# A change to a kernel

A Trainium2 kernel in raw Bass. Each change is traced through the code before it is run; then its result is given, and at the end why.

## The inputs

From the reference program:

~~~python
kernel_name = 'mk_adaln_ffn_d2_seqx_r8_3b3c16'
~~~

The reference program's inputs, by name, type and shape:

~~~text
x: float32 [32, 32, 256]
itok_B_0_7: int32 [32]
L0_cond_weights: float32 [8, 32, 32]
L0_ffn_Wr: float32 [8, 256]
L0_ffn_Wg: float32 [8, 176, 256]
L0_ffn_Wu: float32 [8, 176, 256]
L0_ffn_Wd: float32 [8, 256, 176]
L1_cond_Wg: float32 [256, 1024]
L1_cond_Wu: float32 [256, 1024]
L1_cond_Wd: float32 [1024, 256]
L1_cond_Ag: float32 [8, 256, 16]
L1_cond_Bg: float32 [8, 16, 1024]
L1_cond_Au: float32 [8, 256, 16]
L1_cond_Bu: float32 [8, 16, 1024]
L1_cond_Ad: float32 [8, 1024, 16]
L1_cond_Bd: float32 [8, 16, 256]
L1_ffn_router_w: float32 [16, 256]
L1_ffn_w_gate: float32 [16, 256, 176]
L1_ffn_w_up: float32 [16, 256, 176]
L1_ffn_w_down: float32 [16, 176, 256]
L1_ffn_sh_gate: float32 [256, 704]
L1_ffn_sh_up: float32 [256, 704]
L1_ffn_sh_down: float32 [704, 256]
L1_ffn_sh_gate_w: float32 [256, 1]
~~~

## The kernel

This version passes the check below. Parts that the changes do not touch are left out, as marked.

~~~python
from contextlib import ExitStack
import numpy as np
import concourse.bass as bass
from concourse import mybir
F32 = mybir.dt.float32
F32R = mybir.dt.float32r
BF16 = mybir.dt.bfloat16
I32 = mybir.dt.int32
U32 = mybir.dt.uint32
ALU = mybir.AluOpType
ACT = mybir.ActivationFunctionType
AX_X = mybir.AxisListType.X
P = 128
H = 256
KH = H // P
B, S = 32, 32
N = B * S
NT = N // P
HALF = N // 2
BG = P // S
# ... lines 21 to 24 left out
CAP = max(1, int(1.25 * (N * 2 / E0)))
ED = 2
ES = E0 - ED
PAIR_SLOTS = 2 * CAP
PAIR_TILES = PAIR_SLOTS // P
SHARED_AT = CAP // P
OWN = CAP - SHARED_AT * P
# ... lines 32 to 35 left out
E1, K1 = 16, 4
# ... lines 37 to 43 left out
SLOT_TILES = N * K1 // P + E1 - 1
RING = 4
# ... lines 46 to 51 left out
SPLIT_AT = 6
HALF_I = I_EXP // 2
GU_N = 2 * I_EXP
SLOT_COLS = SLOT_TILES + SLOT_TILES % 2
# ... lines 56 to 62 stand in the diff
WIDTH = {st: (2 * KIN[st] + MOUT[st]) * P for st in STAGES}
WMAX = max(WIDTH.values())
I_REST = I_EXP - P
REST_AT = P // 2
Q_PART = P, P, REST_AT + I_REST
Q_KW = sum(Q_PART)
# ... lines 69 to 82 left out
CS_ID, CS_TRI, CS_N = 0, P, 2 * P
# ... lines 84 to 88 left out
CT_TOK = CT_TILE + SLOT_COLS
CT_DUMP = CT_TOK + NT * K1
# ... lines 91 to 93 left out
CT_N = CT_DUMP0 + Q_TILES
# ... lines 95 to 100 left out
def build(nc, d):
    with ExitStack() as ctx:
        def sb(name, shape, dt=F32):
            return ctx.enter_context(nc.sbuf_tensor(name, shape, dt))
        def sem(name):
            return ctx.enter_context(nc.semaphore(name))
        cst = sb("cst", [P, CS_N])
# ... lines 108 to 112 left out
        cst1 = sb("cst1", [P, CT_N])
        def sb_under(name, shape, dt):
            with nc.sbuf_tensor(name, shape, dt) as store:
                return store
        w1_raw = sb_under("w1_raw", [P, E1 * GU_N], F32)
        w1_lo = sb("w1_lo", [P, E1 * GU_N], F32R)
        w1_raw1 = sb_under("w1_raw1", [P, E1 * GU_N], F32)
        w1_raw1_b = sb_under("w1_raw1_b", [P, 2 * E1 * GU_N], BF16)
        w1_lo1 = sb("w1_lo1", [P, E1 * GU_N], F32R)
        w1_hi1_f = sb_under("w1_hi1_f", [P, E1 * GU_N], F32)
# ... lines 123 to 126 left out
        w1_dn = sb("w1_dn", [P, E1 * 2 * H])
        def carve(store, sizes):
            at, parts_of = 0, []
            for n in sizes:
                parts_of.append(store[:, at:at + n])
                at += n
            return parts_of
# ... lines 134 to 145 left out
        w1_hi_f = sb_under("w1_hi_f", [P, E1 * GU_N], F32)
# ... lines 147 to 176 left out
        r_lg, r_ex = (v.rearrange("p (t e) -> p t e", t=NT) for v in carve(r_lg_ex, [NT * (E1 + 1 + K1)] * 2))
        r_w = sb("r_w", [P, NT, K1])
        r_logit = sb("r_logit", [P, NT, LOGIT1])
        r_sum = sb("r_sum", [P, NT])
        r_rec = sb("r_rec", [P, NT])
# ... lines 182 to 187 stand in the diff
        comb = sb("comb", [P, NT, ED])
        sg = sb("sg", [P, NT])
        sg_b = sb("sg_b", [P, N])
        q_siluA, q_siluC, q_single = carve(sg_b, [CAP, CAP, H])
        q_out2 = [(q_out_rows[:, i * 2 * H:(i + 1) * 2 * H]) for i in range(4)]
        q_out1 = [w1_dn[:, X_TOK_AT - H:X_TOK_AT], q_single]
# ... lines 194 to 202 left out
        slot_i = sb("slot_i", [P, K1, NT], I32)
        place_i = sb("place_i", [P, 2, K1, NT], I32)
# ... lines 205 to 207 left out
        planes = sb("planes", [P, K1, NT], BF16)
        got = sb("got", [P, SLOT_TILES])
        own_f = sb("own_f", [1, SLOT_TILES])
        own = sb("own", [1, SLOT_TILES], I32)
# ... lines 212 to 217 stand in the diff
        w_raw = [sb(f"w_raw{i}", [P, WMAX]) for i in range(2)]
        w_hi = [sb(f"w_hi{i}", [P, WMAX], F32R) for i in range(2)]
        w_lo = [sb(f"w_lo{i}", [P, WMAX], F32R) for i in range(2)]
        silu = [sb(f"silu{i}", [P, HALF]) for i in range(2)]
        hid = [sb(f"hid{i}", [P, HALF]) for i in range(2)]
        hid_parts = sb_under("hid_parts", [P, 4 * HALF], F32)
        hid_hi = [sb(f"hid_hi{i}", [P, HALF], F32R) for i in range(2)]
        hid_lo = [sb(f"hid_lo{i}", [P, HALF], F32R) for i in range(2)]
# ... lines 226 to 240 left out
        oh_tile0, oh_val0 = carve(w1_raw1_b, [K0 * NT * Q_COLS, 2 * K0 * NT * Q_COLS])
        oh_tile0 = oh_tile0.rearrange("p (c k t) -> p c k t", k=K0, t=NT)
        oh_val0 = oh_val0.rearrange("p (j c k t) -> p j c k t", j=2, k=K0, t=NT)
        xgT_hi, xgT_lo = (carve(xgT[:, i * 2 * H:(i + 1) * 2 * H], [H] * 2) for i in range(2))
        t_silu = [silu[i][:, 0:I_EXP] for i in range(2)]
        t_hid = [hid[i][:, q * I_EXP:(q + 1) * I_EXP] for q in range(2) for i in range(2)]
        t_hidT = [sb(f"t_hidT{i}", [HALF_I, 2, P])[:] for i in range(2)]
        t_hidT += [silu[i][0:HALF_I, I_EXP:I_EXP + 2 * P].rearrange("p (k n) -> p k n", k=2) for i in range(2)]
        t_out = [w_raw[i][:, q * H:(q + 1) * H] for i, q in ((0, 1), (1, 0), (1, 1), (0, 0))]
# ... lines 250 to 261 stand in the diff
        GU = [[bank(f"gu{s}{j}") for j in range(2)] for s in range(2)]
        HA = GU[1]
        logit_ps, rank_ps, slot0_ps = GU[1][0], GU[1][1], Y[1][1][:, 0:2 * Q_COLS]
        row_ps = [Y[0][0], Y[1][0], Y[0][1], Y[1][1]]
        q_gu_ps = [GU[0][0][:, 0:CAP], GU[0][1][:, 0:CAP], GU[1][0][:, 0:CAP]]
# ... lines 267 to 270 left out
        at = np.cumsum([0, NT * LOGIT1, NT * E1, E1, ROUTE_N])
# ... lines 272 to 284 left out
        s_in = {k: sem("in_" + k) for k in ("cst", "idx", "small", "wsub", "xtok0", "xtok1", "xT", "cst0", "cst1", "routers", "idx_t")}
# ... lines 286 to 301 left out
        s_bt, s_bc = sem("base_turned"), sem("base_in_sbuf")
# ... lines 303 to 307 left out
        t_hT, t_hTs = sem("tile_hid_turned"), sem("tile_hid_sbuf")
        t_dn, t_put = sem("tile_down"), sem("tile_out_ready")
        s_y = [sem(f"choice_rows_written{j}") for j in range(RING)]
        s_fin, s_fadd = [sem(f"choices_landed{t}") for t in range(NT)], [sem(f"choices_added{t}") for t in range(NT)]
# ... lines 312 to 316 left out
        s_silu, s_prod, s_h = sem("silu_done"), sem("prod_done"), sem("hid_done")
# ... lines 318 to 323 left out
        s_cb16 = sem("consts_ready")
        s_logit, s_lgc, s_rlg, s_exp = sem("logits_done"), sem("logits_read"), sem("shifted_ready"), sem("exp_done")
        s_oh, s_rank = sem("onehot_ready"), sem("rank_done")
# ... lines 327 to 333 stand in the diff
        IN_BEFORE = [16 * (PAIR_TILES - SHARED_AT - 1 if q % 2 else SHARED_AT + 1) for q in range(ES)] + [0] * (XG - ES)
# ... lines 335 to 344 stand in the diff
            return (q_raw[0], q_hi[0], q_lo[0]) if c == ED else (w_raw[c % 2], w_hi[c % 2], w_lo[c % 2])
        def dense_hid(n, s):
            return prod[n] if n < 2 * ED else hid[s]
        def parts_of(c, s):
            if c != ED:
                return hid_hi[s], hid_lo[s]
            return (q_hi[1][:, 0:HALF], q_lo[1][:, 0:HALF]) if s == 0 else rest_parts
        def hid_place(n):
            return {2 * ED - 1: 2 * ED, 2 * ED: 2 * ED - 1}.get(n, n)
        def expert_cols(q):
            at = q % 2 * OWN
# ... lines 356 to 397 left out
        def _(sp):
# ... lines 399 to 424 left out
            sp.dma_start(cst1[:], d["cst1"]).then_inc(s_in["cst1"], 16)
# ... lines 426 to 429 left out
            sp.dma_start(d["y_k"][0:N * K0].rearrange("(p r) h -> p r h", p=P),
                         zeros.unsqueeze(1).broadcast_to([P, N * K0 // P, H])).then_inc(s_cleared, 16)
# ... lines 432 to 445 left out
            for t in range(NT):
                sp.dma_start(q_y[t], d["y_k"][0:N * K0].rearrange("(n k) h -> n k h", k=K0)[t * P:(t + 1) * P]
                             ).then_inc(s_fin[t], 16)
# ... lines 449 to 451 left out
            def w1_piece(k):
                n = W1_EXP * GU_N
                sp.dma_start(w1_raw[:, k * n:(k + 1) * n], d["w1_gu"][:, k * n:(k + 1) * n]).then_inc(s_w1[k], 16)
                at = E1 * GU_N + k * n
                sp.dma_start(w1_raw1[:, k * n:(k + 1) * n], d["w1_gu"][:, at:at + n]).then_inc(s_w1[k], 16)
# ... lines 457 to 471 left out
            def w1_dn_piece(k):
                w = slice(*(e * 2 * H for e in WD_EXPERTS[k]))
                sp.dma_start(w1_dn[0:HALF_I, w], d["w1_dn"][:, w]).then_inc(s_w1d, 16)
            w1_dn_piece(0)
            sp.wait_ge(s_slot, 2)
            w1_dn_piece(1)
            c, par = C0[SH] + 5, (C0[SH] + 5) % 2
# ... lines 479 to 491 stand in the diff
        def _(pool):
            nc.gpsimd.memset(zeros, 0.0).then_inc(s_zero, 1)
            def low(st, c, par):
                for rounded, split, w in ((s_whi, s_wg, gu_cols(st)), (s_whd, s_w, dn_cols(st))):
                    pool.wait_ge(rounded, c + 1)
                    nc.gpsimd.tensor_tensor(w_lo[par][:, w], w_raw[par][:, w], w_hi[par][:, w].bitcast(F32),
                                            ALU.subtract).then_inc(split, 1)
# ... lines 499 to 501 left out
            pool.wait_ge(s_in["cst1"], 16)
            nc.gpsimd.tensor_copy(row_e[:], cst1[:, CT_ROW:CT_ROW + P].unsqueeze(2).broadcast_to([P, P, NT])).then_inc(s_ct, 1)
            nc.gpsimd.tensor_copy(tile_e[:], cst1[:, CT_TILE:CT_TILE + SLOT_COLS].unsqueeze(2).broadcast_to([P, SLOT_COLS, NT])
                                  ).then_inc(s_ct, 1)
            nc.gpsimd.tensor_copy(planes[:].rearrange("p k t -> p (k t)"), cst1[:, CT_TOK:CT_TOK + NT * K1]).then_inc(s_ct, 1)
# ... lines 507 to 544 left out
            nc.gpsimd.tensor_tensor(small_lo[:], small, small_hi[:].bitcast(F32),
                                    ALU.subtract).then_inc(s_small, 1)
            for t in range(1, NT, 2):
                pool.wait_ge(s_fin[t], 16)
                nc.gpsimd.tensor_scalar(q_y[t][:, 0], q_y[t][:, 0], r_w[:, t, 0:1], None, ALU.mult).then_inc(q_wp, 1)
            def w1_low(q):
                pool.wait_ge(s_w1h, q + 1)
                w = split_cols(q)
                nc.gpsimd.tensor_tensor(w1_lo[:, w], w1_raw[:, w], w1_hi[:, w].bitcast(F32),
                                        ALU.subtract).then_inc(s_w1l, 1)
            def gu1_low(q):
                pool.wait_ge(s_gu1h, q + 1)
                w = split_cols(q)
                nc.gpsimd.tensor_tensor(w1_lo1[:, w], w1_raw1[:, w], w1_hi1[:, w].bitcast(F32),
                                        ALU.subtract).then_inc(s_gu1l, 1)
# ... lines 560 to 574 left out
            def scatter(i, j):
                pool.wait_ge(t_put, i + 1)
                nc.gpsimd.indirect_dma_start(d["y_k"], bass.IndirectOffsetOnAxis(ap=put[:, i:i + 1], axis=0), t_out[j], None
                                             ).then_inc(s_y[j], 16)
# ... lines 579 to 587 left out
                pool.wait_ge(s_u, 2 * (C0[SH] + 2) + q + 1)
                for i in range(3 * q + 3, 3 * q + 6):
                    gather(i, i)
            for i in range(15, AHEAD):
# ... lines 592 to 597 stand in the diff
            def round_gate_up(st, c, par):
                act.wait_ge(s_raw[par], 8 * (c - par) + 16)
                if c == C0[COND]:
                    act.wait_ge(s_d, hid_place(2 * c - 3) + 1)
# ... lines 602 to 604 left out
                A.activation(w_hi[par][:, w], w_raw[par][:, w], ACT.Copy).then_inc(s_whi, 1)
            def round_down(st, c, par):
                wait_pos(act, s_d, 2 * c - 2)
                w = dn_cols(st)
                A.activation(w_hi[par][:, w], w_raw[par][:, w], ACT.Copy).then_inc(s_whd, 1)
# ... lines 610 to 617 left out
            def hid_high(st, n, s, tail=False):
# ... lines 619 to 628 left out
                A.activation(out[rows(tail)], src[rows(tail)], ACT.Copy).then_inc(s_hh, 1)
# ... lines 630 to 643 left out
            for s in range(2):
                act.wait_ge(s_xc, s + 1)
                for m in range(KH):
                    A.activation(act_f[:, m, half(s)], Y[m][s][:], ACT.Copy).then_inc(s_actf, 1)
            for s in range(2):
                for m in range(KH):
                    act.wait_ge(s_actf, s * KH + m + 1)
                    A.activation(act_hi[:, m, half(s)], act_f[:, m, half(s)], ACT.Copy).then_inc(s_acth, 1)
            for b in range(4):
                act.wait_ge(s_x0t, b + 1)
                A.activation(x_rows[:, 2 * b:2 * b + 2].rearrange("p t h -> p (t h)"), row_ps[b][:], ACT.Copy).then_inc(s_x0c, 1)
# ... lines 655 to 715 left out
            for w, rounded in ((gu_cols(L0), s_whi), (dn_cols(L0), s_whd)):
                A.activation(hi[:, w], q_raw[0][:, w], ACT.Copy).then_inc(rounded, 1)
# ... lines 718 to 725 left out
            for s in range(2):
                for m in range(KH):
                    act.wait_ge(s_x1, s * KH + m + 1)
                    A.activation(act_hi[:, m, half(s)], xT[:, m, half(s)], ACT.Copy).then_inc(s_acth, 1)
            for s in range(2):
                for j in range(2):
                    act.wait_ge(s_lam, 2 * s + j + 1)
                    A.activation(la_hi[:, j, half(s)], la[:, j, half(s)], ACT.Copy).then_inc(s_lah, 1)
            def w1_high(q):
                act.wait_ge(s_w1[q], W1_BEFORE[q] + 32)
                w = split_cols(q)
                A.activation(w1_hi[:, w], w1_raw[:, w], ACT.Copy).then_inc(s_w1h, 1)
            def gu1_high(w):
                A.activation(w1_hi1[:, w], w1_raw1[:, w], ACT.Copy).then_inc(s_gu1h, 1)
# ... lines 740 to 745 left out
            for s in range(2):
                act.wait_ge(s_lam, 4 + s + 1)
                A.activation(la_hi[:, 0, half(s)], la[:, 0, half(s)], ACT.Copy).then_inc(s_lah, 1)
            for s in range(2):
                act.wait_ge(s_bd, s + 1)
                for m in range(KH):
                    A.activation(act_f[:, m, half(s)], Y[m][s][:], ACT.Copy).then_inc(s_actf, 1)
            c = C0[SH]
            def turned(b):
                act.wait_ge(s_x2t, b + 1)
                A.activation(x_tok[:, 2 * b:2 * b + 2].rearrange("p t h -> p (t h)"), turn_ps[:],
                             ACT.Copy).then_inc(s_x2c, 1)
            def turned_in(i):
# ... lines 759 to 761 left out
                A.activation(xgT_hi[i % 2], xgT_ps(i), ACT.Copy).then_inc(t_xh, 1)
# ... lines 763 to 767 left out
            def gate_spread(s):
                act.wait_ge(s_sgp, s + 1)
                A.activation(sg_b[:, half(s)], turn_ps[:], ACT.Copy).then_inc(s_sgb, 1)
            def sized(f, k):
                f(SH, c + k, (c + k) % 2)
# ... lines 773 to 779 stand in the diff
            shared(1, 0, lambda: turned(3))
            sized(round_down, 2)
            shared(1, 1)
# ... lines 783 to 796 left out
            def step(i, j):
# ... lines 798 to 804 left out
                if 2 <= i < 4:
                    s = i - 2
                    act.wait_ge(s_bt, s + 1)
                    for b in range(2):
                        A.activation(base(s * NT // 2 + 2 * b, 2), Y[b][s][:], ACT.Copy).then_inc(s_bc, 1)
                if i == 2:
# ... lines 811 to 813 left out
                    A.activation(w_hi[par][:, tail_cols], w_raw[par][:, tail_cols], ACT.Copy).then_inc(s_whi, 1)
            run_tiles(step)
            act.wait_ge(t_hd, SLOT_TILES)
            for u in LATE:
                s, tail = u % 2, u >= 2
                if tail:
                    act.wait_ge(s_u, 2 * (c + NA) + s + 1)
                else:
# ... lines 822 to 831 stand in the diff
            def chain(ins):
                count[0] += 1
                ins.then_inc(s_chain, 1)
                dve.wait_ge(s_chain, count[0])
# ... lines 836 to 840 left out
            V.tensor_tensor(subj_oh[:], cst0[:, CI_IOTA:CI_IOTA + SUBJ].unsqueeze(1).broadcast_to([P, NT, SUBJ]),
                            idx_t[:].unsqueeze(2).broadcast_to([P, NT, SUBJ]), ALU.is_equal).then_inc(s_soh, 1)
            dve.wait_ge(s_soh, 1)
            dve.wait_ge(s_in["wsub"], 16)
            for q in range(4):
# ... lines 846 to 849 left out
                V.tensor_tensor(wblk[:, t], wsel[:, t].unsqueeze(2).broadcast_to(dim),
                                blkm.unsqueeze(1).unsqueeze(3).broadcast_to(dim), ALU.mult).then_inc(s_blk, 1)
# ... lines 852 to 854 left out
            dve.wait_ge(s_in["cst"], 16)
            V.tensor_copy(tri[:], cst[:, CS_TRI:CS_TRI + P]).then_inc(s_cb16, 1)
            V.memset(ones[:], 1.0).then_inc(s_cb16, 1)
            def act_low(s):
                for m in range(KH):
                    dve.wait_ge(s_acth, s * KH + m + 1)
                    V.tensor_tensor(act_lo[:, m, half(s)], act_f[:, m, half(s)], act_hi[:, m, half(s)].bitcast(F32),
                                    ALU.subtract).then_inc(s_actl, 1)
# ... lines 863 to 866 left out
            def product(st, n, s, out, tail=False):
# ... lines 868 to 870 left out
                V.tensor_tensor(out[rows(tail)], silu[s][rows(tail)], up[rows(tail)], ALU.mult).then_inc(s_prod, 1)
            def weigh(c, s):
                n = 2 * c + s
                dve.wait_ge(s_prod, n + 1)
                if c < ED:
                    dve.wait_ge(s_sprS, n + 1)
                    V.tensor_tensor(prod[n], prod[n], comb_b[c][:, half(s)], ALU.mult).then_inc(s_h, 1)
                    return
                dve.wait_ge(s_cb2, ED)
                V.tensor_tensor(hid[s][:], prod[s][:], comb_b2[:, half(s)], ALU.mult).then_inc(s_h, 1)
            def hid_low(n, s, tail=False):
# ... lines 882 to 886 left out
                V.tensor_tensor(lo[rows(tail)], src[rows(tail)], hi[rows(tail)].bitcast(F32), ALU.subtract).then_inc(s_hl, 1)
# ... lines 888 to 896 left out
            for t in range(NT):
                ins = V.max(r_top[:, t, :], r_gate[:, t, 0:E0])
            chain(ins)
            for t in range(NT):
                ins = V.max_index(r_idx[:, t, :], r_top[:, t, :], r_gate[:, t, 0:E0])
# ... lines 902 to 906 left out
            peak = r_top[:, :, 0:1]
# ... lines 908 to 913 left out
            for k in range(K0):
                ins = V.scalar_tensor_tensor(out=r_kept[:, k, :, 0:E0], in0=rank[:, k], scalar=float(CAP),
# ... lines 916 to 920 left out
            for k in range(K0):
                ins = V.tensor_tensor(at_slot[:, k], rank[:, k, :, ED:E0], off, ALU.add)
            ins.then_inc(s_rkr, 1)
            dve.wait_ge(s_rkr, 1)
            for k in range(K0):
                ins = V.tensor_tensor(at_slot[:, k], at_slot[:, k], r_kept[:, k, :, ED:E0], ALU.mult)
            chain(ins)
            for k in range(K0):
                ins = V.reduce_sum(slot_k[:, k], at_slot[:, k], axis=AX_X)
# ... lines 930 to 961 left out
            for k in range(K0):
                ins = V.tensor_tensor(r_oh[:, k, :, 0:E0], r_kept[:, k, :, 0:E0],
# ... lines 964 to 1000 left out
            for v in (*q_hA, *q_hC):
                ins = V.memset(v, 0.0)
# ... lines 1003 to 1029 left out
            for t in range(NT):
                dve.wait_ge(*((q_wp, t // 2 + 1) if t % 2 else (q_wa, t // 2 + 1)))
                V.scalar_tensor_tensor(out=q_y[t][:, 0], in0=q_y[t][:, 1], scalar=r_w[:, t, 1:2], in1=q_y[t][:, 0],
                                       op0=ALU.mult, op1=ALU.add).then_inc(q_sum, 1)
            dve.wait_ge(s_in["xT"], 16)
            for s in range(2):
                dve.wait_ge(s_y0, s + 1)
                for m in range(KH):
                    V.tensor_tensor(xT[:, m, half(s)], xT[:, m, half(s)], Y[m][s][:], ALU.add).then_inc(s_x1, 1)
                for m in range(KH):
                    dve.wait_ge(s_acth, 4 + s * KH + m + 1)
                    V.tensor_tensor(act_lo[:, m, half(s)], xT[:, m, half(s)], act_hi[:, m, half(s)].bitcast(F32),
                                    ALU.subtract).then_inc(s_actl, 1)
            dve.wait_ge(s_cb16, 3)
            def keep_adapter(j, s, ps):
                mask = lmask[:, s * B // 2:(s + 1) * B // 2].unsqueeze(2).broadcast_to([P, B // 2, S])
                V.tensor_tensor(la[:, j, half(s)].rearrange("p (b t) -> p b t", t=S),
                                ps[:].rearrange("p (b t) -> p b t", t=S), mask, ALU.mult).then_inc(s_lam, 1)
            def lora_low(j, s, done):
                dve.wait_ge(s_lah, done)
                V.tensor_tensor(la_lo[:, j, half(s)], la[:, j, half(s)], la_hi[:, j, half(s)].bitcast(F32),
                                ALU.subtract).then_inc(s_lal, 1)
# ... lines 1052 to 1064 left out
            for s in range(2):
# ... lines 1066 to 1068 left out
                for m in range(KH):
                    dve.wait_ge(s_acth, 8 + s * KH + m + 1)
                    V.tensor_tensor(act_lo[:, m, half(s)], act_f[:, m, half(s)], act_hi[:, m, half(s)].bitcast(F32),
                                    ALU.subtract).then_inc(s_actl, 1)
# ... lines 1073 to 1077 left out
            def weights_low(k, w, rounded, split):
                par = (c + k) % 2
                dve.wait_ge(rounded, c + k + 1)
                dve.wait_ge(split, c + k)
                V.tensor_tensor(w_lo[par][:, w], w_raw[par][:, w], w_hi[par][:, w].bitcast(F32),
                                ALU.subtract).then_inc(split, 1)
            def gate_up_low(k):
# ... lines 1085 to 1090 stand in the diff
                ins = V.max(r_top[:, t, :], r_logit[:, t, 0:E1])
            chain(ins)
# ... lines 1093 to 1099 stand in the diff
                                  r_idf[:, :, 0:K1].rearrange("p t k -> p k t").unsqueeze(3).broadcast_to(dim), ALU.is_equal))
            chain(V.tensor_tensor(r_kept[:, 0:2], r_oh[:, 0:2], r_oh[:, 2:4], ALU.add))
# ... lines 1102 to 1110 stand in the diff
            chain(V.tensor_tensor(r_thr[:], count_ps.unsqueeze(2).broadcast_to(dim),
                                  cst1[:, CT_THR:CT_THR + NT].unsqueeze(1).broadcast_to(dim), ALU.is_gt))
            chain(V.reduce_sum(tiles[:], r_thr[:], axis=AX_X))
            chain(V.tensor_tensor(r_cmp[:], tiles[:].unsqueeze(1).broadcast_to([P, E1, E1]),
                                  cst1[:, CT_LT:CT_LT + E1 * E1].rearrange("p (e f) -> p e f", e=E1), ALU.mult))
            chain(V.reduce_sum(ahead[:], r_cmp[:], axis=AX_X))
            V.tensor_tensor(upto[:], ahead[:], tiles[:], ALU.add)
            chain(V.tensor_scalar(first[:], ahead[:], float(P), -1.0, ALU.mult, ALU.add))
# ... lines 1119 to 1135 left out
            def slot_values(h):
# ... lines 1137 to 1140 left out
                V.tensor_tensor(oh_val[:, 1, :, ks], oh_tile[:, :, ks], planes[:, ks].unsqueeze(1).broadcast_to(dim),
                                ALU.mult).then_inc(s_ohs, 1)
# ... lines 1143 to 1148 left out
            shared_low(1, 0)
            slot_values(1)
            dve.wait_ge(s_exp, 2)
            V.tensor_scalar(r_max[:], r_ex[:, :, E1], 1.0, None, ALU.add)
# ... lines 1153 to 1159 stand in the diff
            chain(V.tensor_tensor(r_w[:], r_w[:], r_rec[:].unsqueeze(2).broadcast_to([P, NT, K1]), ALU.mult))
            shared_prod(1, 1)
            dve.wait_ge(s_slot, 2)
            chain(V.reduce_sum(got[:], slot_ps.rearrange("p (j c) -> p c j", j=2)[:, 0:SLOT_TILES], axis=AX_X))
            chain(V.tensor_scalar(get_i[:], got[:], -1.0, 0.0, ALU.add, ALU.max))
            V.tensor_scalar(get[:], get_i[:], N - 1, None, ALU.bitwise_and).then_inc(t_get, 1)
            shared_low(1, 1)
# ... lines 1167 to 1173 stand in the diff
            V.tensor_tensor(own_cmp, cst1[0:1, CT_TILE:CT_TILE + SLOT_TILES].unsqueeze(2).broadcast_to(dim),
                            upto[0:1, :].unsqueeze(1).broadcast_to(dim), ALU.is_ge).then_inc(s_own, 1)
            shared_prod(2, 0)
            dve.wait_ge(s_own, 1)
            chain(V.reduce_sum(own_f[:], own_cmp, axis=AX_X))
            V.tensor_scalar(own[:], own_f[:], float(E1 - 1), None, ALU.min).then_inc(s_ids, 1)
# ... lines 1180 to 1184 left out
            def gu1_last_low(q):
                dve.wait_ge(s_gu1h, GU1_FIRST + q + 1)
                w = last_cols(q)
                V.tensor_tensor(w1_lo1[:, w], w1_raw1[:, w], w1_hi1[:, w].bitcast(F32), ALU.subtract).then_inc(s_gu1l, 1)
            def turned_low(i):
                dve.wait_ge(t_xh, i + 1)
                V.tensor_tensor(xgT_lo[i % 2], xgT_ps(i), xgT_hi[i % 2].bitcast(F32), ALU.subtract).then_inc(t_xl, 1)
# ... lines 1192 to 1200 left out
            def gate_shared(s):
                dve.wait_ge(s_sgb, 2)
                dve.wait_ge(s_d, 2 * (C0[SH] + NA) - 1 + s)
                for m in range(KH):
                    V.tensor_tensor(gated[s][m], Y[m][s][:], sg_b[:, half(s)], ALU.mult).then_inc(s_gated, 1)
            def add_x1(s):
                dve.wait_ge(s_gated, KH * (s + 1))
                for m in range(KH):
                    V.tensor_tensor(xT[:, m, half(s)], xT[:, m, half(s)], gated[s][m], ALU.add).then_inc(s_res, 1)
            def hidden(i):
# ... lines 1211 to 1213 left out
                if i >= DEPTH:
                    dve.wait_ge(t_hT, i - DEPTH + 1)
                V.tensor_tensor(t_hid[i % DEPTH], t_silu[i % 2], tile_gu(i)[:, I_EXP:GU_N], ALU.mult).then_inc(t_hd, 1)
            def output(i):
                dve.wait_ge(t_dn, i + 1)
                j = i % RING
                if i >= RING:
                    dve.wait_ge(s_y[j], Y_BEFORE[j] + 4 * (i - j))
                V.tensor_copy(t_out[j], out_ps[i % 2]).then_inc(t_put, 1)
            def turned_hidden(i):
                dve.wait_ge(t_hT, i + 1)
                if i >= DEPTH:
                    dve.wait_ge(t_dn, i - DEPTH + 1)
# ... lines 1227 to 1245 left out
            output(SLOT_TILES - 4)
            turned_hidden(SLOT_TILES - 1)
            for i in range(SLOT_TILES - 3, SLOT_TILES):
                output(i)
            def late_product(u):
                n, tail = 2 * (c + NA) + LATE.index(u), u >= 2
                dve.wait_ge(s_u, n + 1)
                dve.wait_ge(s_silu, n + 1)
# ... lines 1254 to 1290 stand in the diff
            def mm3(out, w, x, start, stop):
                T.matmul(out, w[0], x[0], start=start, stop=False)
                T.matmul(out, w[0], x[1], start=False, stop=False)
                return T.matmul(out, w[1], x[0], start=False, stop=stop)
# ... lines 1295 to 1297 left out
            A = slice(None)
# ... lines 1299 to 1319 left out
            def x_by_rows(s):
                pe.wait_ge(s_in["cst"], 16)
                for t in range(s * NT // 2, (s + 1) * NT // 2):
                    for m in range(KH):
                        at = t % 2 * H + m * P
# ... lines 1325 to 1346 left out
            def q_turn_in(q):
                p, at = q // 2 * PAIR_TILES, q % 2 * (SHARED_AT + 1)
# ... lines 1349 to 1356 left out
            def q_gate_up(q):
# ... lines 1358 to 1365 left out
                at = 0
# ... lines 1367 to 1674 left out
            def late_gate_up(s):
# ... lines 1676 to 1679 left out
                for j, done in ((0, s_g), (1, s_u)):
                    for k in range(KH):
                        off = (j * KH + k) * P
                        ins = mm3(late_ps[s][j][:], parts((w_hi[k4 % 2], w_lo[k4 % 2]), A, slice(off, off + P)),
                                  parts(ACTV, A, k, half(s)), k == 0, k == KH - 1)
                    ins.then_inc(done, 1)
            def late_tail(s):
                k5 = c + NA + 1
                pe.wait_ge(s_wg, k5 + 1)
                for k in range(KH):
                    ins = mm3(late_ps[2 + s][0][:], parts((w_hi[k5 % 2], w_lo[k5 % 2]), A, slice(k * P, (k + 1) * P)),
                              parts(ACTV, A, k, half(s)), k == 0, k == KH - 1)
                ins.then_inc(s_u, 1)
            def late_down(q, s, tail):
                par, u = (c + q) % 2, 2 * (q - NA) + s
                pe.wait_ge(s_prod, 2 * (c + NA) + LATE.index(u) + 1)
                for t in range(NT // 2):
                    ins = T.matmul(Y[t // 2][s][:, (t % 2) * H:(t % 2 + 1) * H],
                                   late_hid[u][rows(tail), t * P:(t + 1) * P], w_raw[par][rows(tail), dn_cols(SH)],
                                   start=tail and t % 2 == 0, stop=not tail and t % 2 == 1)
                ins.then_inc(s_d, 1)
            pe.wait_ge(t_hd, SLOT_TILES)
            for s in range(2):
                late_tail(s)
            for s in range(2):
                late_gate_up(s)
            pe.wait_ge(t_put, SLOT_TILES)
            for s in range(2):
# ... lines 1708 to 1719 stand in the diff
    def cols(w):
        return w.reshape(k // P, P, n, P).transpose(2, 1, 0, 3).reshape(n, P, k)
    return np.ascontiguousarray(np.concatenate([cols(gate), cols(up), down.reshape(n, P, -1)], axis=2))
def on_partitions(w):
    return w.reshape(KH, P, -1).transpose(1, 0, 2)
def kernel(**inputs):
# ... lines 1726 to 1737 left out
    for k in range(KH):
        g, u = (w[ED:, :, k * P:(k + 1) * P].transpose(0, 2, 1) for w in (g0, u0))
        at = k * Q_KW
# ... lines 1741 to 1758 left out
    w1_dn = a["L1_ffn_w_down"].reshape(E1, 2, HALF_I, H).transpose(2, 0, 1, 3).reshape(HALF_I, -1)
# ... lines 1760 to 1762 left out
    routers = np.concatenate([
        on_partitions(a["L0_ffn_Wr"].T).reshape(P, -1),
        on_partitions(np.concatenate([a["L1_ffn_router_w"].T, a["L1_ffn_sh_gate_w"], np.zeros((H, 1), np.float32)],
                                     axis=1)).reshape(P, -1)], axis=1)
    cst = np.zeros((P, CS_N), np.float32)
    cst[:, CS_ID:CS_ID + P] = np.eye(P)
    cst[:, CS_TRI:CS_TRI + P] = np.triu(np.ones((P, P)))
    cst0 = np.zeros((P, CI_N), np.float32)
    cst0[:, CI_IOTA:CI_IOTA + E1] = np.arange(E1)
    cst0[np.arange(P), CI_BLK + np.arange(P) // S] = 1
    cst0[:, CI_AD] = np.arange(P) // RANK
    cst1 = np.zeros((P, CT_N), np.float32)
    cst1[:, CT_LT:CT_LT + E1 * E1] = np.tril(np.ones((E1, E1)), -1).reshape(-1)
    cst1[:, CT_THR:CT_THR + NT] = P * np.arange(NT)
    cst1[:, CT_ROW:CT_ROW + P] = np.arange(P)
    cst1[:, CT_TILE:CT_TILE + SLOT_COLS] = np.arange(SLOT_COLS)
    cst1[:, CT_TOK:CT_TOK + NT * K1] = P * np.arange(NT * K1)
    cst1[:, CT_P1] = np.arange(P) + 1
    cst1[:, CT_DUMP:CT_DUMP + SLOT_TILES] = N * K1 + np.arange(P)[:, None] + P * (np.arange(SLOT_TILES) % RING)
    cst1[:, CT_OFF:CT_OFF + ES] = CAP * np.arange(ES)
    cst1[:, CT_DUMP0:CT_DUMP0 + Q_TILES] = N * K0 + np.arange(P)[:, None] + P * np.arange(Q_TILES)
    arrays = {
        "w0s": w0s, "cst0": cst0, "cst1": cst1, "w1_gu": w1_gu, "w1_dn": w1_dn, "cst": cst, "idx": a["itok_B_0_7"].reshape(1, B),
        "idx_t": np.repeat(a["itok_B_0_7"].reshape(NT, BG), S, axis=1).T, "small": small, "routers": routers,
        "wsub": np.tile(a["L0_cond_weights"].transpose(1, 0, 2), (BG, 1, 1)),
        "x_tok": x.reshape(NT, P, H).transpose(1, 0, 2), "xT": on_partitions(x.T), "w0": w0, "wc": wc,
        "ws": ws,
    }
    arrays = {k: np.ascontiguousarray(v) for k, v in arrays.items()}
# ... lines 1792 to 1796 left out
    d["y_k"] = nc.dram_tensor("y_k", (N * K1 + RING * P, H), F32, kind="Internal").ap()
# ... lines 1798 to 1801 left out
~~~

## The check

Each version is built for the chip and then run in the instruction-level simulator with its race detector on. The run must end, and the outputs must be finite and agree with the reference within bounds. A version can fail by a data race, a semaphore race, a deadlock, NaN or inf, wrong values, a read of memory that it has not written, or a refusal by the build. The simulator fills memory that was never written with NaN and refuses most reads of bytes that still belong to an earlier tile.

## Change 1, to the kernel above

~~~diff
--- before.py
+++ after.py
@@ -56,7 +56,7 @@
 ROUTE_N = 2 * SLOT_COLS
 NA = 4
 OH_HALF = K1 // 2
-ON_PE = 5
+ON_DVE = 5
 LATE = (2, 3, 0, 1)
 KIN = {st: KH + (st == COND) for st in STAGES}
 MOUT = {st: KH + (st == COND) for st in STAGES}
@@ -182,6 +182,7 @@
         r_choose = sb("r_choose", [P, H])
         r_gate, r_top, r_idx = (v.rearrange("p (t e) -> p t e", t=NT) for v in carve(r_choose, [NT * E1, NT * 8, NT * 8]))
         r_idx = r_idx.bitcast(U32)
+        r_ord = r_choose[:, 0:NT * 8].rearrange("p (t e) -> p t e", t=NT)
         r_idf = sb("r_idf", [P, NT, 8])
         r_oh = sb("r_oh", [P, K1, NT, E1])
         r_ohb = sb("r_ohb", [P, K0, NT, E0], BF16)
@@ -212,6 +213,8 @@
         empty = sb("empty", [P, SLOT_TILES])
         choice = sb("choice", [P, SLOT_TILES], I32)
         y_row = sb("y_row", [P, SLOT_TILES])
+        y_of_k = sb("y_of_k", [P, SLOT_TILES])
+        y_p, y_t = (sb(name, [P, SLOT_TILES], I32) for name in ("y_p", "y_t"))
         get_i = sb("get_i", [P, SLOT_TILES], I32)
         get = sb("get", [P, SLOT_TILES], I32)
         put = sb("put", [P, SLOT_TILES], U32)
@@ -250,12 +253,17 @@
         def base(t, n=1):
             s, b, at = t // (NT // 2), t % (NT // 2) // 2, t % 2 * H
             return xT[:, b, s * HALF + at:s * HALF + at + n * H]
-        late_f = w1_raw[:, 0:4 * HALF]
+        late_f = w1_raw[:, NT // 2 * H:NT // 2 * H + 4 * HALF]
         late_silu = [silu[0][:], silu[1][:], late_f[:, 0:HALF], late_f[:, HALF:2 * HALF]]
         late_hid = [hid[0][:], hid[1][:], late_f[:, 2 * HALF:3 * HALF], late_f[:, 3 * HALF:]]
-        diags = w1_dn[:, 3 * K1 * H:3 * K1 * H + (NT - ON_PE) * K1 * P]
         own_cmp = xgT_f[0:1, 0:SLOT_TILES * E1].rearrange("p (i e) -> p i e", e=E1)
-        y_in = [v.rearrange("p (k h) -> p k h", k=K1) for v in carve(w1_raw1, [K1 * H] * 5) + carve(w1_dn, [K1 * H] * 3)]
+        y_in_at = [[w1_dn[:, h * NT // 2 * H:(h + 1) * NT // 2 * H] for h in range(2)],
+                   [w[:, 0:NT // 2 * H] for w in (w1_hi_f, w1_raw)],
+                   [w[:, 0:NT // 2 * H] for w in (w1_hi1_f, w1_raw1)],
+                   [w1_dn[:, (2 + h) * NT // 2 * H:(3 + h) * NT // 2 * H] for h in range(2)]]
+        y_in_at = [[v.rearrange("p (t h) -> p t h", h=H) for v in halves] for halves in y_in_at]
+        def y_in(t, k):
+            return y_in_at[k][t // (NT // 2)][:, t % (NT // 2)]
         def bank(name):
             return ctx.enter_context(nc.psum_tensor(name, [P, 512], F32))
         Y = [[bank(f"y{m}{s}") for s in range(2)] for m in range(KH)]
@@ -327,7 +335,7 @@
         s_cmb, s_sprd, s_sprS = sem("comb_ready"), sem("comb_spread"), sem("comb_spread_sbuf")
         s_la, s_lam, s_lah, s_lal = sem("lora_done"), sem("lora_masked"), sem("lora_hi"), sem("lora_lo")
         s_bd, s_ha = sem("cond_done"), sem("lora_down_done")
-        s_diag, s_ysum = sem("weights_on_diagonals"), sem("choices_summed")
+        s_wtd = sem("choices_weighted")
         s_own, s_ct = sem("experts_compared"), sem("slot_tables_ready")
         s_gated, s_res = sem("shared_gated"), sem("residual_out")
         q_in, q_st, q_rw, q_dw = t_in[0:ES], s_y[0:ES // 2], s_w1[0:2], s_w1[2:5]
@@ -335,10 +343,6 @@
         Y_BEFORE = [16 * PAIR_TILES] * (ES // 2) + [0] * (RING - ES // 2)
         W1_BEFORE = [16 * ES // 2] * 2 + [16 * ES // 3] * 3 + [0] * (W1_PIECES - 5)
         block = ctx.enter_context(nc.Block())
-        sum_ps = [GU[0][0], GU[0][1], GU[1][0], GU[1][1]]
-        def diag(t, k):
-            at = ((t - ON_PE) * K1 + k) * P
-            return diags[:, at:at + P]
         def half(s):
             return slice(s * HALF, (s + 1) * HALF)
         def w_of(c):
@@ -479,13 +483,16 @@
             sp.wait_ge(s_w, c - 1)
             for w in (tail_cols, dn_cols(SH)):
                 sp.dma_start(w_raw[par][:, w], d["w"][SH][c - C0[SH], :, w]).then_inc(s_raw[par], 16)
-            for j in range(RING):
-                sp.wait_ge(s_y[j], Y_BEFORE[j] + 16 * len(range(j, SLOT_TILES, RING)))
+            for k in range(K1):
+                last_of_k = SLOT_TILES - K1 + k
+                for j in range(RING):
+                    sp.wait_ge(s_y[j], Y_BEFORE[j] + 16 * len(range(j, last_of_k + 1, RING)))
+                for h in range(2):
+                    t = slice(h * NT // 2, (h + 1) * NT // 2)
+                    sp.dma_start(y_in_at[k][h], d["y_k"][k * N:(k + 1) * N].rearrange("(p t) h -> p t h", p=P)[:, t]
+                                 ).then_inc(s_fin[2 * k + h], 16)
             for t in range(NT):
-                sp.dma_start(y_in[t], d["y_k"][0:N * K1].rearrange("(n k) h -> n k h", k=K1)[t * P:(t + 1) * P]
-                             ).then_inc(s_fin[t], 16)
-            for t in range(NT):
-                sp.wait_ge(s_fadd[t], K1 + 1 if t < ON_PE else 2)
+                sp.wait_ge(s_fadd[t], K1 + 1)
                 sp.dma_start(d["out"][t * P:(t + 1) * P], base(t)).then_inc(s_out, 16)
             sp.wait_ge(s_out, 16 * NT)
         @block.gpsimd
@@ -592,6 +599,13 @@
                 gather(i, i % XG)
             for i in range(SLOT_TILES):
                 step(i, i % RING)
+            pool.wait_ge(s_bc, 2 * KH)
+            for k in range(K1):
+                for t in range(ON_DVE, NT):
+                    pool.wait_ge(s_wtd, k * (NT - ON_DVE) + t - ON_DVE + 1)
+                    if k:
+                        pool.wait_ge(s_fadd[t], k)
+                    nc.gpsimd.tensor_tensor(base(t), base(t), y_in(t, k), ALU.add).then_inc(s_fadd[t], 1)
         @block.scalar
         def _(act):
             A = nc.scalar
@@ -773,7 +787,7 @@
             sized(round_weights, 1)
             shared(0, 0, lambda: turned(0))
             act.wait_ge(s_rlg, 2)
-            A.activation(r_ex[:], r_lg[:], ACT.Exp).then_inc(s_exp, 1)
+            A.activation(r_ex[:, :, 0:E1 + 1], r_lg[:, :, 0:E1 + 1], ACT.Exp).then_inc(s_exp, 1)
             shared(0, 1, lambda: turned(1))
             sized(round_gate_up, 2)
             turned(2)
@@ -822,10 +836,10 @@
                     act.wait_ge(s_g, 2 * (c + NA) + s + 1)
                 gate = late_ps[u][0][0:SH_TAIL if tail else P]
                 A.activation(late_silu[u][rows(tail)], gate, ACT.Silu).then_inc(s_silu, 1)
-            act.wait_ge(t_dn, SLOT_TILES)
-            for t in range(ON_PE, NT):
-                for k in range(K1):
-                    A.activation(diag(t, k), cst[:, CS_ID:CS_ID + P], ACT.Copy, scale=r_w[:, t, k:k + 1]).then_inc(s_diag, 1)
+            for k in range(K1):
+                act.wait_ge(s_fin[2 * k + 1], 32)
+                for t in range(ON_DVE, NT):
+                    A.activation(y_in(t, k), y_in(t, k), ACT.Copy, scale=r_w[:, t, k:k + 1]).then_inc(s_wtd, 1)
         @block.vector
         def _(dve):
             count = [0]
@@ -1085,6 +1099,7 @@
                 weights_low(k, gu_cols(SH), s_whi, s_wg)
             def down_low(k):
                 weights_low(k, dn_cols(SH), s_whd, s_w)
+            V.memset(r_idf[:, :, K1:], -float(2 * E1))
             dve.wait_ge(s_logit, 2)
             chain(V.tensor_copy(r_logit[:], logit1_ps.rearrange("p (t e) -> p t e", t=NT)))
             for t in range(NT):
@@ -1093,7 +1108,12 @@
             for t in range(NT):
                 ins = V.max_index(r_idx[:, t, :], r_top[:, t, :], r_logit[:, t, 0:E1])
             chain(ins)
-            chain(V.tensor_copy(r_idf[:], r_idx[:]))
+            chain(V.tensor_copy(r_idf[:, :, 0:K1], r_idx[:, :, 0:K1]))
+            chain(V.tensor_scalar(r_idf[:, :, 0:K1], r_idf[:, :, 0:K1], -1.0, None, ALU.mult))
+            for t in range(NT):
+                ins = V.max(r_ord[:, t, :], r_idf[:, t, :])
+            chain(ins)
+            chain(V.tensor_scalar(r_idf[:, :, 0:K1], r_ord[:, :, 0:K1], -1.0, None, ALU.mult))
             shared_prod(0, 0)
             dim = [P, K1, NT, E1]
             chain(V.tensor_tensor(r_oh[:], cst0[:, CI_IOTA:CI_IOTA + E1].unsqueeze(1).unsqueeze(1).broadcast_to(dim),
@@ -1102,9 +1122,7 @@
             V.tensor_tensor(multi[:], r_kept[:, 0], r_kept[:, 1], ALU.add).then_inc(s_oh, 1)
             peak = r_top[:, :, 0:1]
             V.tensor_tensor(r_lg[:, :, 0:E1], r_logit[:, :, 0:E1], peak.broadcast_to([P, NT, E1]), ALU.subtract)
-            V.tensor_scalar(r_lg[:, :, E1], r_logit[:, :, E1], -1.0, None, ALU.mult)
-            V.tensor_tensor(r_lg[:, :, E1 + 1:], r_top[:, :, 0:K1], peak.broadcast_to([P, NT, K1]),
-                            ALU.subtract).then_inc(s_rlg, 1)
+            V.tensor_scalar(r_lg[:, :, E1], r_logit[:, :, E1], -1.0, None, ALU.mult).then_inc(s_rlg, 1)
             shared_low(0, 0)
             dve.wait_ge(s_rank, 2)
             dim = [P, E1, NT]
@@ -1153,7 +1171,9 @@
             chain(V.reduce_sum(r_sum[:], r_ex[:, :, 0:E1], axis=AX_X))
             V.reciprocal(sg[:], r_max[:]).then_inc(s_cmb, 1)
             chain(V.reciprocal(r_rec[:], r_sum[:]))
-            chain(V.tensor_tensor(r_w[:], r_ex[:, :, E1 + 1:], r_rec[:].unsqueeze(2).broadcast_to([P, NT, K1]), ALU.mult))
+            chain(V.tensor_tensor(r_oh[:], r_oh[:], r_ex[:, :, 0:E1].unsqueeze(1).broadcast_to([P, K1, NT, E1]), ALU.mult))
+            chain(V.reduce_sum(r_w[:].rearrange("p t k -> p k t"), r_oh[:], axis=AX_X))
+            chain(V.tensor_tensor(r_w[:], r_w[:], r_rec[:].unsqueeze(2).broadcast_to([P, NT, K1]), ALU.mult))
             chain(V.reduce_sum(r_sum[:], r_w[:], axis=AX_X))
             chain(V.tensor_scalar(r_sum[:], r_sum[:], 1e-9, None, ALU.max))
             chain(V.reciprocal(r_rec[:], r_sum[:]))
@@ -1167,7 +1187,10 @@
             chain(V.scalar_tensor_tensor(out=empty[:], in0=got[:], scalar=0.0, in1=cst1[:, CT_DUMP:CT_DUMP + SLOT_TILES],
                                          op0=ALU.is_equal, op1=ALU.mult))
             chain(V.tensor_scalar(choice[:], get_i[:], N.bit_length() - 1, None, ALU.arith_shift_right))
-            chain(V.scalar_tensor_tensor(out=y_row[:], in0=get[:], scalar=float(K1), in1=choice[:], op0=ALU.mult, op1=ALU.add))
+            V.tensor_scalar(y_p[:], get_i[:], P - 1, None, ALU.bitwise_and)
+            chain(V.tensor_scalar(y_t[:], get_i[:], P.bit_length() - 1, None, ALU.arith_shift_right))
+            chain(V.scalar_tensor_tensor(out=y_of_k[:], in0=choice[:], scalar=float(N - NT), in1=y_t[:], op0=ALU.mult, op1=ALU.add))
+            chain(V.scalar_tensor_tensor(out=y_row[:], in0=y_p[:], scalar=float(NT), in1=y_of_k[:], op0=ALU.mult, op1=ALU.add))
             V.tensor_tensor(put[:], y_row[:], empty[:], ALU.add)
             gate_up_low(3)
             dim = [1, SLOT_TILES, E1]
@@ -1254,37 +1277,29 @@
                 up = late_ps[u][1]
                 V.tensor_tensor(late_hid[u][rows(tail)], late_silu[u][rows(tail)], up[rows(tail)], ALU.mult).then_inc(s_prod, 1)
             def add_choice(t, k):
+                dve.wait_ge(s_fin[2 * k + t // (NT // 2)], 32)
                 if k:
                     dve.wait_ge(s_fadd[t], k)
-                else:
-                    dve.wait_ge(s_fin[t], 32)
-                V.scalar_tensor_tensor(out=base(t), in0=y_in[t][:, k], scalar=r_w[:, t, k:k + 1], in1=base(t),
+                V.scalar_tensor_tensor(out=base(t), in0=y_in(t, k), scalar=r_w[:, t, k:k + 1], in1=base(t),
                                        op0=ALU.mult, op1=ALU.add).then_inc(s_fadd[t], 1)
-            def add_choices(t0, t1):
-                for k in range(K1):
-                    for t in range(t0, t1):
-                        add_choice(t, k)
+            def add_choices(k):
+                for t in range(ON_DVE):
+                    add_choice(t, k)
             def add_shared(t):
                 s, q = t // (NT // 2), t % (NT // 2)
                 dve.wait_ge(s_d, 2 * (c + NC[SH]) - 1 + s)
-                if t < ON_PE:
-                    dve.wait_ge(s_fadd[t], K1)
+                dve.wait_ge(s_fadd[t], K1)
                 V.scalar_tensor_tensor(out=base(t), in0=Y[q // 2][s][:, (q % 2) * H:(q % 2 + 1) * H], scalar=sg[:, t:t + 1],
                                        in1=base(t), op0=ALU.mult, op1=ALU.add).then_inc(s_fadd[t], 1)
-            dve.wait_ge(t_hT, SLOT_TILES)
-            def add_sum(t):
-                dve.wait_ge(s_ysum, t - ON_PE + 1)
-                dve.wait_ge(s_fadd[t], 1)
-                V.tensor_tensor(base(t), base(t), sum_ps[t - ON_PE][:, 0:H], ALU.add).then_inc(s_fadd[t], 1)
-            for u in LATE:
+            for u in LATE[:3]:
                 late_product(u)
             dve.wait_ge(s_bc, 2 * KH)
-            add_choices(0, 2)
-            add_choices(2, 5)
+            add_choices(0)
+            late_product(LATE[3])
+            for k in range(1, K1):
+                add_choices(k)
             for t in range(NT):
                 add_shared(t)
-            for t in range(ON_PE, NT):
-                add_sum(t)
         @block.tensor
         def _(pe):
             T = nc.tensor
@@ -1708,12 +1723,6 @@
                 late_down(NA + 1, s, True)
             for s in range(2):
                 late_down(NA, s, False)
-            for t in range(ON_PE, NT):
-                pe.wait_ge(s_diag, (t - ON_PE + 1) * K1)
-                pe.wait_ge(s_fin[t], 32)
-                for k in range(K1):
-                    ins = T.matmul(sum_ps[t - ON_PE][:, 0:H], diag(t, k), y_in[t][:, k], start=k == 0, stop=k == K1 - 1)
-                ins.then_inc(s_ysum, 1)
 def chunks(gate, up, down):
     k, i = gate.shape
     n = i // P
~~~

### Trace

1. Hunks in order.
 - `ON_PE` becomes `ON_DVE` (5).
 - `r_ord` is a view of `r_choose[:, 0:64]`.
 - New tiles `y_of_k`, `y_p`, `y_t`.
 - `late_f` moves to `w1_raw` columns 1024..3071. `diags` goes. `y_in` becomes `y_in(t, k)` over `w1_dn`, `w1_hi_f`, `w1_raw`, `w1_hi1_f`, `w1_raw1`.
 - `s_diag` and `s_ysum` give way to `s_wtd`; `sum_ps` and `diag` go.
 - SP loads `y_k` one choice at a time, in two halves, on `s_fin[2k+h]`; output waits for `s_fadd[t]` at 5.
 - Pool gets an add loop for t = 5..7.
 - ACT's Exp covers 17 columns; its diagonals become in-place weighting.
 - DVE sorts the chosen indices, forms `r_w` from `r_oh`, computes new `y_row`, and reorders late products and adds.
 - PE loses the summing matmuls.

2. Sizes. N = 1024, NT = 8, K1 = 4, so `SLOT_TILES` = 32 + 15 = 47 and NT//2·H = 1024 columns. `w1_dn` has 16·512 = 8192 columns, and `y_in_at[3]` ends at 4096. The three new tiles take 188 bytes each per partition; the complete space total cannot be formed from the printed lines.

3. Does the new row number match the load? `CT_TOK` holds 128·(k·8+t), so `get_i` = 1024k + 128t + p. Then `y_p` = p, `y_t` = 8k + t, `choice` = k. `y_of_k` = k·1016 + 8k + t = 1024k + t, and `y_row` = 1024k + 8p + t. The load views `y_k[k*N:(k+1)*N]` as "(p t) h", so row 8p + t goes to partition p, tile t. Trial: k=3, t=7, p=127 gives 3072+1016+7 = 4095, the last real row. An empty slot has `get_i` 0, hence `y_row` 0 and `put` equal to the dump row. These agree. `y_p` is unchained, but two chained instructions on the same queue stand before its reader, and the first waits on `y_t`, issued after it.

4. Are the choices sorted? `r_idf[:, :, K1:]` is set to -32 and 0:4 to -index. `V.max` over exactly eight values returns them in descending order, so the smallest index comes first and the four -32 values last. Negating gives ascending expert numbers. The memset precedes several chained instructions before the max. `r_ord` covers columns 0..63, inside the old `r_gate` (0..127), while `r_top` starts at 128 and `r_idx` at 192. Layer 1 takes its max from `r_logit`, so in the printed lines nothing needs `r_gate` any more.

5. SP's early load is the sharp question: can a row of choice 0 still be unwritten after tiles 0..43? Choice k is the k-th smallest of four distinct experts, so its expert is at most 12+k. The tiles of experts 0..12+k number at most floor(32 + (13+k)·127/128). For k=0 this is floor(44.898) = 44, last tile 43; for k=1, 45 tiles, last 44; for k=3, 47, last 46. `last_of_k` = 43+k, an exact match in the worst case. Waits at k=0 are 11 landings on each ring slot; at k=3 they are 12, 12, 12, 11, total 47.

6. Can a count on `s_y[j]` be filled by a later scatter? `output(44)` waits on `s_y[0]` for 16·11 beyond `Y_BEFORE` before `t_put` allows scatter 44. Increments of one ring slot are therefore serial. Page "DMA: Bandwidth & Descriptors" of the Trainium skill warns of two in-flight DMAs on one semaphore; that does not arise here.

7. Scatters 44..46 may be in flight during the k=0 load. Tile 44 belongs to expert 13 or above, so it holds choice 1 or above, or a dump row; its rows miss [0, 1024). The same bound holds for each k. Whether the detector would treat an indirect scatter as touching the entire tensor is testable against the old code: scatters i and i+1 already fly unordered in the ring, with dump rows separated by `P * (i % RING)`. A tensor-wide rule would already have reported those.

8. Does the load overwrite weights that PE still needs? After tile 43 landed, tiles 44..46 use experts 13..15; unused ones clamp to 15 through `min` with `E1 - 1`. `w1_dn` for expert 13 starts at 6656, above 4096. The gate-up halves lose columns 0..1023 only; expert 13 starts at 13·`GU_N`. The value of `I_EXP` is left out; 13·`GU_N` exceeds 1024 for any `I_EXP` above 39, and `I_REST` = `I_EXP` - 128 makes it larger. The tile's weight reads themselves are left out; the pieces of `w1_piece` are expert-major. Lower experts' reads ended before their tiles' scatters landed.

9. `late_f` against `y_in_at[1][1]`: columns 1024..3071 against 0..1023 of `w1_raw`, disjoint. Late silu waits for `t_hd` 47, when gate-ups are all done. Width 16·`GU_N` is at least 4096 for `I_EXP` ≥ 128.

10. The removed `dve.wait_ge(t_hT, SLOT_TILES)` guarded `hid` against transposes. `turned_hidden(SLOT_TILES - 1)` waits on `t_hT` for 47 earlier on the same queue, so the guard stays. ACT's removed `t_dn` wait protected the diagonals only; `silu` writes come after it in neither version.

11. `s_fin`: each of eight gets 16 in layer 0 and 16 here. `s_fin[2k + t//4]` at 32 covers DVE; ACT uses `s_fin[2k+1]` for t = 5..7, the second half. Index 7 is the last. DVE reads t=4 from that half while ACT rewrites 5..7, separate columns.

12. Pool and `s_wtd`: for k=0, t=5 waits 1; k=2, t=6 waits 8; k=3, t=7 waits 12. ACT emits 12 in that order. `s_fadd[t]` for t ≥ 5 reaches 4 by Pool, with each add waiting on the previous; then `add_shared` waits for 4 and raises it to 5, and SP waits for 5. For t < 5 DVE does all five. `s_bc` at 4 precedes the first Pool access to `base`. Pool's operands are all SBUF, and no partition offset occurs.

13. ACT's scale reads `r_w`: DVE wrote it before the outputs, and the path `t_put`, scatter, `s_y`, SP load, `s_fin` orders it. The deadlock question: loads need only scatters, all of whose producers precede the new blocks. `late_product(LATE[3])` after `add_choices(0)` waits on PE gate-up, which waits on nothing from those adds. `late_down` counts follow `LATE.index`. No cycle.

14. Gating weights: `r_oh` times exp, summed over experts, equals the exp at each sorted expert, shape [P,4,8] into a permuted `r_w`. Exp columns 0..16 are all written, and `s_rlg` still rises once per layer. Does something overwrite `r_oh` between its comparison and this late read? It is its own `sb` tile; a view of it for `oh_tile` or similar would sit in left-out lines, so this stays open without evidence against it. The in-place product could hurt a later reader of `r_oh`; no printed later reader exists.

15. The removed PE matmuls leave `Y` and the late banks as they were; `add_shared` still waits on `s_d` for each half. No wait on `s_ysum` or `s_diag` remains.

16. Weighing: no fault follows from the printed lines. The riskiest new access is the early load of choice 0 over `y_k` and live weight tiles, closed by `last_of_k = SLOT_TILES - K1 + k` with the sorted `r_ord`. Residual risks are the longer life of `r_oh` and space. The forecast is that the version passes.

Verdict before the run: it passes the check (chance of passing: 77 in 100).

### Result

The version passed the check. It also gave the right result on a Trainium2 chip.

## Why change 1 passed

A near version failed with a data race:

~~~text
RaceCondition: Single-core race (core 0)
WRITE(w1_raw) without proper synchronization with prior op READ(w1_raw) which is DVE instruction #494, but this WRITE is only synchronized with DVE instructions through #491. The current op is SDMA packets on HWDGE queue of SP (qSPDynamicHW) engines 0,1,2,3,4,5,6,7,8,9,10,11,12,13,14,15 (#74 on engine 0).
Prior Instruction I-2687 : DVE TensorTensor wait:S[silu_done]>=31 out=[dt.float32@w1_raw_set+361472:[[5632, 64], [1, 512]]] in=[dt.float32@w1_raw_set+360448:[[5632, 64], [1, 512]], dt.float32@gu00_set+32768:[[512, 64], [1, 512]]] op=AluOpType.mult  update:S[prod_done]++1
[cut]
~~~

From that version to this one (the hunks that bear on the fault; 4 others are left out):

~~~diff
--- before.py
+++ after.py
@@ -252,5 +254,5 @@
             s, b, at = t // (NT // 2), t % (NT // 2) // 2, t % 2 * H
             return xT[:, b, s * HALF + at:s * HALF + at + n * H]
-        late_f = w1_raw[:, 0:4 * HALF]
+        late_f = w1_raw[:, NT // 2 * H:NT // 2 * H + 4 * HALF]
         late_silu = [silu[0][:], silu[1][:], late_f[:, 0:HALF], late_f[:, HALF:2 * HALF]]
         late_hid = [hid[0][:], hid[1][:], late_f[:, 2 * HALF:3 * HALF], late_f[:, 3 * HALF:]]
~~~

The easiest place to break is the scratch for the late products, which shares `w1_raw` with `y_in_at[1][1]`. SP loads the second half of choice 1 (tiles 4 to 7) into `w1_raw` columns 0 to 1023 once scatters 0 to 44 have landed (`last_of_k` is 44). DVE runs `late_product` only after `output(46)`, and no wait makes the load follow it.

The near version's `late_f = w1_raw[:, 0:4 * HALF]` put `late_silu[2]` in columns 0 to 511. The message shows this. With 5632 columns per row, input offset 360448 is partition 64, column 0, and output offset 361472 is column 1024, which is `late_hid[2]`. The SP write was ordered only through DVE #491, while the reader was #494. This fits #491 being `output(44)`, with two more outputs before the product (likely; the message does not name #491).

The load could therefore replace silu values before their product read them.

`late_f = w1_raw[:, NT // 2 * H:NT // 2 * H + 4 * HALF]` moves the scratch to columns 1024 to 3071. The load stays in 0 to 1023, so the two need no order. The deciding rule, that an unordered write and read of the same bytes race, comes from the message; the column ranges come from the code. The four other hunks are not printed; they are left out as not bearing on the fault.

The trace in hindsight. The forecast was right. Step 9 decided it: the scratch and the load occupy columns 1024 to 3071 and 0 to 1023 of `w1_raw`, so they are disjoint. Step 16 ranked the early load of choice 0 as riskiest, while the near version broke on the choice 1 load into `w1_raw`. Step 7 leaned on a guess about how the detector treats indirect scatters. Steps 8 and 14 leaned on left-out lines, the tile weight reads and possible views of `r_oh`. The pass settles for these runs that space sufficed and that no reported conflict or wrong value came from these. The message also fixes `GU_N`: 5632 / 16 = 352, so expert 13 starts at column 4576, clear of the loaded columns and of the late scratch.

To carry over. When loads are moved earlier into retired weight storage, compare their column ranges with every scratch view of that storage, and check whether the load's waits cover the scratch's last reader.
